# A change to a kernel

A Trainium2 kernel in raw Bass. Each change is traced through the code before it is run; then its result is given, and at the end why.

## The inputs

From the reference program:

~~~python
kernel_name = 'mk_prb_d1_jaxref_r4_5bc7a8'
_drawn_inputs = setup_inputs
def setup_inputs(seed: int=0):
    np.random.seed(seed)
    _w = jnp.asarray
    def _L0_attn_setup():
        import jax, jax.numpy as jnp
        import numpy as np
        D_MODEL = 256
        N_HEADS = 16
        D_HEAD = D_MODEL // N_HEADS
        WIN = 64
        NEG_INF = -1e+30
        def _band_mask(nb: int):
            ti = jnp.arange(WIN)[:, None]
            tj = jnp.arange(2 * WIN)[None, :]
            base = (tj >= ti + 1) & (tj <= ti + WIN)
            first = base & (tj >= WIN)
            rest = jnp.broadcast_to(base, (nb - 1, WIN, 2 * WIN))
            return jnp.concatenate([first[None], rest], axis=0)
        key = jax.random.key(seed)
        k1, k2, k3 = jax.random.split(key, 3)
        B, L = (4, 1024)
        x = jax.random.normal(k1, (B, L, D_MODEL), dtype=jnp.float32)
        w_qkv = jax.random.normal(k2, (D_MODEL, 3 * D_MODEL), dtype=jnp.float32) * (1.0 / np.sqrt(D_MODEL))
        w_out = jax.random.normal(k3, (D_MODEL, D_MODEL), dtype=jnp.float32) * (1.0 / np.sqrt(D_MODEL))
        return {'x': x, 'w_qkv': w_qkv, 'w_out': w_out}
    _L0_attn_in = _L0_attn_setup()
    def _L0_ffn_setup():
        import jax, jax.numpy as jnp
        import numpy as np
        E = 8
        K = 2
        CAP_FACTOR = 1.0
        key = jax.random.key(seed)
        k0, k1, k2, k3 = jax.random.split(key, 4)
        B, S, M, H = (4, 512, 256, 1024)
        x = jax.random.normal(k0, (B, S, M), jnp.float32)
        wg = jax.random.normal(k1, (M, E), jnp.float32) * 0.02
        w1 = jax.random.normal(k2, (E, M, H), jnp.float32) * 0.02
        b1 = jnp.zeros((E, H), jnp.float32)
        w2 = jax.random.normal(k3, (E, H, M), jnp.float32) * 0.02
        b2 = jnp.zeros((E, M), jnp.float32)
        return {'x': x, 'wg': wg, 'w1': w1, 'b1': b1, 'w2': w2, 'b2': b2}
    _L0_ffn_in = _L0_ffn_setup()
    _d = {'L0_attn_x': _L0_attn_in['x'], 'L0_attn_w_qkv': _L0_attn_in['w_qkv'], 'L0_attn_w_out': _L0_attn_in['w_out'], 'L0_ffn_wg': _L0_ffn_in['wg'], 'L0_ffn_w1': _L0_ffn_in['w1'], 'L0_ffn_b1': _L0_ffn_in['b1'], 'L0_ffn_w2': _L0_ffn_in['w2'], 'L0_ffn_b2': _L0_ffn_in['b2']}
    _x0 = _d['L0_attn_x']
    _d['L0_attn_x'] = jax.random.normal(jax.random.fold_in(jax.random.key(seed), 1), (4, 1024, 256), dtype=_x0.dtype)
    del _x0
    return _d
def setup_inputs(seed=0):
    import zlib
    import numpy as np
    out = dict(_drawn_inputs(seed))
    spreads = {'L0_ffn_b1': (0.0, 0.1), 'L0_ffn_b2': (0.0, 0.1)}
    factors = {}
    for name, (base, spread) in spreads.items():
        noise = np.random.default_rng([zlib.crc32(name.encode()), seed]).standard_normal(out[name].shape)
        drawn = base * np.exp(spread * noise) if base else spread * noise
        out[name] = jnp.asarray(drawn.astype(out[name].dtype))
    for name, factor in factors.items():
        out[name] = (out[name] * factor).astype(out[name].dtype)
    return out
~~~

## The kernel

This version passes the check below. Parts that the changes do not touch are left out, as marked.

~~~python
import concourse.bass as bass
from concourse import mybir
from contextlib import ExitStack
fp32 = mybir.dt.float32
fp32r = mybir.dt.float32r
bf16 = mybir.dt.bfloat16
u32 = mybir.dt.uint32
i32 = mybir.dt.int32
ALU = mybir.AluOpType
ACT = mybir.ActivationFunctionType
AX = mybir.AxisListType
P = 128
B, L, D = 4, 1024, 256
N = B * L
KD = D // P
NT = N // P
E, K, H = 8, 2, 1024
CAP = K * N // E
HC = H // P
ST = CAP // P
HALF = CAP // 2
NH, DH, WIN = 16, 16, 64
# ... lines 23 to 37 left out
def split_products(pe, out, pairs, n_start=True, n_stop=True):
    last, n = None, 3 * len(pairs)
    i = 0
    for lh, ll, rh, rl in pairs:
        for a, b in ((lh, rh), (lh, rl), (ll, rh)):
            last = pe.matmul(out, a, b, start=(n_start and i == 0), stop=(n_stop and i == n - 1))
            i += 1
    return last
def norm_phase(nc, m, x, xn_dram, wg, b1, w_qkv, w_out, w1):
    G, C = 4, 4
    TURNS = NT // (G * C)
    ctx = ExitStack()
    with ctx:
        sb = lambda n, s, d: ctx.enter_context(nc.sbuf_tensor(n, s, d))
        sem = lambda n: ctx.enter_context(nc.semaphore(n))
        ps = lambda n: ctx.enter_context(nc.psum_tensor(n, [P, 512], fp32))
# ... lines 54 to 57 left out
        total, gap, spread, gap2, mean, var, std, rstd, shift = (
# ... lines 59 to 70 left out
        T_OF = lambda n: n if n <= C else n - C
# ... lines 72 to 83 left out
        t_done, xT_done = sem("n_t_done"), sem("n_xT_done")
        lT_done, lT_copied, l_done, l_copied = sem("n_lT_done"), sem("n_lT_copied"), sem("n_l_done"), sem("n_l_copied")
        b1_t = sem("n_b1_t")
        xv = x.rearrange("b (t p) d -> p (b t) d", p=P)
# ... lines 88 to 90 left out
        def normalise(eng, n, tiles):
            i, c = n // C, n % C
            for j in tiles:
                eng.tensor_scalar(xnb[c][:, i * G + j, :], xin[c][:, i * G + j, :], mean[:, n, j:j + 1], rstd[:, n, j:j + 1],
                                  ALU.subtract, ALU.mult).then_inc(norm_done[c], 1)
        @block.sync
        def _(sp):
            for i in range(TURNS):
                for c in range(C):
                    t = (i * C + c) * G
                    sp.dma_start(xin[c][:, i * G:(i + 1) * G, :], xv[:, t:t + G, :]).then_inc(x_in[i * C + c], 16)
# ... lines 102 to 112 left out
        def _(pool):
            pool.memset(m.eye[:, :], 0.0).then_inc(made, 1)
# ... lines 115 to 119 left out
            for sign in (1, -1):
                pool.wait_ge(made, n)
                for first in range(2):
                    for s in range(2):
                        part = m.mask[s * WIN:(s + 1) * WIN, first, :]
# ... lines 125 to 140 left out
        def _(dve):
            def link(ins, value):
                ins.then_inc(chain, 1)
                dve.wait_ge(chain, value)
            def statistics(n):
                dve.wait_ge(x_in[n], 16)
                for j in range(G):
                    ins = dve.bn_stats(stats[:, n, j, :], xin[n % C][:, n // C * G + j, :])
# ... lines 149 to 161 left out
            def finish(q):
                pair = slice(2 * q, 2 * q + 2)
                dve.wait_ge(std_done, q + 1)
                dve.reciprocal(rstd[:, pair, :], std[:, pair, :]).then_inc(recip_done, 1)
# ... lines 166 to 190 left out
        def _(act):
# ... lines 192 to 202 left out
            def scaled(q):
                act.wait_ge(rstd_done, q + 1)
                for h in range(2):
                    n = 2 * q + h
                    i, c = n // C, n % C
                    for j in ON_ACT[q][h]:
                        act.activation(xnb[c][:, i * G + j, :], xin[c][:, i * G + j, :], ACT.Identity,
                                       scale=rstd[:, n, j:j + 1], bias=shift[:, n, j:j + 1]).then_inc(norm_done[c], 1)
            def logits_out(i):
                act.wait_ge(lT_done, i + 2)
                act.activation(lT[:, :], psL[:, :], ACT.Copy).then_inc(lT_copied, 1)
            def logits_in(i):
                act.wait_ge(l_done, i + 1)
                act.activation(m.logits[:, i * C * G:(i + 1) * C * G, :].rearrange("p (c j) e -> p j c e", c=C),
                               psX[:, :].rearrange("p (j c r) -> p j c r", j=G, c=C)[:, :, :, 0:E],
                               ACT.Copy).then_inc(l_copied, 1)
            roots(0)
            for n in range(TURNS * C):
# ... lines 221 to 227 left out
                for k in range(KD):
                    act.wait_ge(t_done, (i + 1) * TD + c * KD + k + 1)
                    act.activation(xT[:, T_OF(n), k, :], psT[c % 2 * 2 + k][:, :], ACT.Copy).then_inc(xT_done, 1)
# ... lines 231 to 235 left out
        def _(pe):
# ... lines 237 to 239 left out
            pe.sem_inc(t_done, TD)
# ... lines 241 to 243 left out
            for i in range(TURNS):
                for c in range(C):
                    pe.wait_ge(norm_done[c], G * (i + 1))
                    pe.wait_ge(xT_done, i * TD + KD * (c + 1))
                    for k in range(KD):
                        for j in range(G):
                            last = pe.transpose(psT[c % 2 * 2 + k][:, j * P:(j + 1) * P],
                                                xnb[c][:, i * G + j, k * P:(k + 1) * P], m.eye[:, :])
                        last.then_inc(t_done, 1)
                pe.wait_ge(xT_done, 4 + (i + 1) * TD)
                pe.wait_ge(lT_copied, i + 1)
                for k in range(KD):
                    for c in range(C):
                        last = pe.matmul(psL[32 * c:32 * c + E, :], wgs[:, k, :], xT[:, T_OF(i * C + c), k, :],
                                         start=(k == 0), stop=(k == KD - 1))
                last.then_inc(lT_done, 1)
                pe.wait_ge(lT_copied, i + 2)
                pe.wait_ge(l_copied, i + 1)
                for j in range(G):
                    last = pe.transpose(psX[:, j * P:(j + 1) * P], lT[:, j * P:(j + 1) * P], m.eye[:, :])
                last.then_inc(l_done, 1)
            pe.wait_ge(w_in, 16)
            pe.transpose(psB[:, 0:E * HC], raw_b1[:, :], m.eye[0:E * HC, 0:E * HC]).then_inc(b1_t, 1)
def route_phase(nc, m, xn_dram, w2, b2):
    C = K * NT
    ctx = ExitStack()
    with ctx:
        sb = lambda n, s, d: ctx.enter_context(nc.sbuf_tensor(n, s, d))
        sem = lambda n: ctx.enter_context(nc.semaphore(n))
        ps = lambda n: ctx.enter_context(nc.psum_tensor(n, [P, 512], fp32))
# ... lines 274 to 293 left out
        R = 16
# ... lines 295 to 301 left out
        UT, UL = L // 2 // P, L // 2
        xTh, xTl = m.xTh0, m.xTl0
        psA = [ps(f"r_psA{i}") for i in range(2)]
        item_done, item_free = sem("r_item_done"), sem("r_item_free")
# ... lines 306 to 323 left out
        def _(sp):
# ... lines 325 to 328 left out
            sp.wait_ge(item_free, 2 * 2 + UT)
            sp.wait_ge(pads, 1)
            sp.dma_start(m.vs0[0:WIN, 1:UT, :], m.va0[WIN:P, 0:UT - 1, :]).then_inc(m.shift_in, 16)
            sp.dma_start(m.vs0[WIN:P, :, :], m.va0[0:WIN, :, :]).then_inc(m.shift_in, 16)
        @block.gpsimd
        def _(pool):
# ... lines 335 to 349 left out
            for g in range(C // R):
# ... lines 351 to 353 left out
                for r in BY_POOL:
                    ins = pool.tensor_scalar(ohV[:, g % 2, r, 0, :], ohA[:, g % 2, r, :], float((g * R + r) % NT), 0.0,
                                             ALU.mult, ALU.add)
                ins.then_inc(hot_tile, 1)
        @block.scalar
        def _(act):
# ... lines 360 to 363 left out
            act.activation(m.wout_h[:, :, :], m.raw_out[:, :, :], ACT.Copy).then_inc(wout_high, 1)
            for n in range(4):
                act.wait_ge(item_done, n + 1)
                if n % 2 == 0:
                    for s in range(2):
                        ins = act.activation(m.q0[:, n // 2, :, s, :],
                                             psA[n % 2][:, :].rearrange("p (n t) -> p n t", t=WIN),
                                             ACT.Copy, scale=m.parity[:, s:s + 1])
                else:
                    ins = act.activation(m.k0[:, n // 2, WIN:WIN + UL], psA[n % 2][:, :], ACT.Copy)
                ins.then_inc(item_free, 1)
            for g in range(C // R):
# ... lines 376 to 383 left out
                act.activation(value_cols(m.va0[:, g, :]),
                               psA[g % 2][:, 0:D].rearrange("p (h s d) -> p h s d", s=2, d=DH), ACT.Copy).then_inc(item_free, 1)
        @block.tensor
        def _(pe):
# ... lines 388 to 392 left out
            for n in range(4):
                if n >= 2:
                    pe.wait_ge(item_free, n - 1)
# ... lines 396 to 400 left out
            for g in range(C // R):
                pe.wait_ge(item_free, 4 + g - 1)
# ... lines 403 to 406 left out
                for part in (hot_b, hot_tile, hot_place):
                    pe.wait_ge(part, g + 1)
                for r in range(R):
                    last = pe.matmul(tab_ps[:, 0:2 * E * ST], ohB[:, g % 2, :, r],
                                     ohV[:, g % 2, r, :, :].rearrange("p a c -> p (a c)"), start=False, stop=False)
                last.then_inc(hot_used, 1)
            pe.matmul(tab_ps[:, 0:2 * E * ST], zeros[:, :], zeros[:, :], start=False, stop=True).then_inc(tab_done, 1)
        @block.vector
        def _(dve):
            count = [0]
            def link(ins):
                count[0] += 1
                ins.then_inc(chain, 1)
                dve.wait_ge(chain, count[0])
# ... lines 421 to 425 left out
            ins = dve.tensor_tensor(shifted[:, :, :], m.logits[:, :, :], tokb(top[:, :]), ALU.subtract)
            ins.then_inc(sh_done, 1)
# ... lines 428 to 446 left out
            for e in range(E):
                ins = dve.tensor_tensor_scan(cum[:, :, e], keep[:, :], tot[:, :, e], 0.0, ALU.mult, ALU.add)
# ... lines 449 to 459 left out
            for g in range(C // R):
                if g >= 2:
                    dve.wait_ge(hot_used, g - 1)
                dve.tensor_tensor(ohA[:, g % 2, :, :], iota_a[:, :].unsqueeze(1).broadcast_to([P, R, E * ST]),
                                  along(abf[:, 0, :], g, slice(0, R)), ALU.is_equal).then_inc(hot_a, 1)
                dve.wait_ge(hot_a, g + 1)
                dve.tensor_tensor(ohV[:, g % 2, BY_DVE, 0, :], ohA[:, g % 2, BY_DVE, :],
                                  along(iota_t[:, :, :].rearrange("p k t -> p (k t)"), g, BY_DVE), ALU.mult)
                dve.tensor_tensor(ohB[:, g % 2, :, :], iota_b[:, :, :], wide(abf[:, 1, :], g, P), ALU.is_equal).then_inc(hot_b, 1)
            link(dve.tensor_scalar(valid[:, :], pos[:, :], float(CAP), None, ALU.is_lt))
            dve.tensor_tensor(m.gates[:, :], topv[:, :, :].rearrange("p k t -> p (k t)"), valid[:, :], ALU.mult)
            link(dve.tensor_tensor(kept[:, :], pos[:, :], valid[:, :], ALU.mult))
            link(dve.scalar_tensor_tensor(base[:, :], eid8[:, :, :].rearrange("p k t -> p (k t)"), float(CAP), kept[:, :],
                                          ALU.mult, ALU.add))
            link(dve.tensor_scalar(m.slots[:, :], base[:, :], float(E * CAP), None, ALU.add))
# ... lines 475 to 478 left out
            link(dve.scalar_tensor_tensor(m.token_of[:, :], tab_ps[:, 0:E * ST], float(P), tabp[:, :],
                                          ALU.mult, ALU.add))
def moe_phase(nc, m, xn_dram, w1, w2, y_dram):
    YR, FR = len(m.y_out), 4
    ctx = ExitStack()
    with ctx:
        sb = lambda n, s, d: ctx.enter_context(nc.sbuf_tensor(n, s, d))
        sem = lambda n: ctx.enter_context(nc.semaphore(n))
        ps = lambda n: ctx.enter_context(nc.psum_tensor(n, [P, 512], fp32))
# ... lines 488 to 495 left out
        psF = [ps(f"m_psF{i}") for i in range(4)]
        psY = [ps(f"m_psY{i}") for i in range(2)]
        psT = [ps(f"m_psT{i}") for i in range(2)]
# ... lines 499 to 502 left out
        t_done = sem("m_t_done")
# ... lines 504 to 522 left out
        def _(sp):
# ... lines 524 to 528 left out
            def body(e, last):
                if not last:
# ... lines 531 to 542 left out
        def _(pool):
            def gathers(e, first):
                rows = m.token_of if first else idx
                if not first:
                    alone(pool, t_done, e * TG)
                    pool.tensor_copy(idx[:, :], m.token_of[:, bass.ds(e * ST, ST)]).then_inc(idx_done, 1)
                    alone(pool, idx_done, e)
                for j in range(ST):
                    pool.indirect_dma_start(xg[j][:, :], None, xn_dram,
                                            bass.IndirectOffsetOnAxis(ap=rows[:, j:j + 1], axis=0))\
                        .then_inc(xg_in[j], 16)
            def split_w2(e, first):
                if not first:
# ... lines 556 to 570 left out
        def _(act):
            def w1_high(e):
                act.wait_ge(raw1_in, (e + 1) * 16)
                act.activation(w1h[:, :, :], raw1[:, :, :], ACT.Copy).then_inc(w1h_done, 1)
            def x_high(e, groups):
                for g in groups:
                    act.wait_ge(t_done, e * TG + g + 1)
                    act.activation(xh[:, g % KD, (g // KD) * HALF:(g // KD + 1) * HALF], psT[g % 2][:, :], ACT.Copy)\
# ... lines 579 to 581 left out
            def body(e, last):
# ... lines 583 to 593 left out
                if not last:
# ... lines 595 to 598 left out
        def _(dve):
# ... lines 600 to 603 left out
            def x_low(e, groups):
                for g in groups:
                    k, half = g % KD, g // KD
                    dve.wait_ge(xh_done, e * TG + g + 1)
                    dve.tensor_tensor(xl[:, k, half * HALF:(half + 1) * HALF], psT[g % 2][:, :],
                                      xh[:, k, half * HALF:(half + 1) * HALF].bitcast(fp32), ALU.subtract)\
                        .then_inc(xl_done, 1)
            def y_row(e, s):
                dve.wait_ge(y_done, (e + 1) * ST + s + 1)
                dve.wait_ge(y_out[s % YR], 16 * (ST // YR * e + s // YR + 1))
                dve.tensor_tensor(yb[:, s % YR:s % YR + 1, :], psY[s % 2][:, 0:D].unsqueeze(1),
                                  m.b2b[:, bass.ds(e, 1), :], ALU.add).then_inc(yb_done, 1)
# ... lines 616 to 621 left out
            def body(e, last):
# ... lines 623 to 628 left out
                for s in range(ST):
                    y_row(e, s)
                    if s == 1 and not last:
                        w1_low(e + 1)
                    if s in EARLY and not last:
# ... lines 634 to 636 left out
        def _(pe):
            def transposes(e, groups):
                for g in groups:
                    k, half = g % KD, g // KD
                    pe.wait_ge(xl_done, e * TG + g + 1)
                    for j in range(ST // 2):
                        if k == 0:
                            pe.wait_ge(xg_in[half * ST // 2 + j], (e + 1) * 16)
                        last = pe.transpose(psT[g % 2][:, j * P:(j + 1) * P],
                                            xg[half * ST // 2 + j][:, k * P:(k + 1) * P], m.eye[:, :])
                    last.then_inc(t_done, 1)
            pe.sem_inc(xl_done, 2)
            pe.sem_inc(y_done, ST)
            for j in range(ST // 2):
                pe.wait_ge(xg_in[j], 16)
                for k in range(KD):
                    last = pe.transpose(psT[k][:, j * P:(j + 1) * P], xg[j][:, k * P:(k + 1) * P], m.eye[:, :])
                    if j == ST // 2 - 1:
                        last.then_inc(t_done, 1)
            def body(e, last):
                pe.wait_ge(w1h_done, e + 1)
                pe.wait_ge(w1l_done, e + 1)
                for u in range(U):
                    half, c = u // HC, u % HC
                    if c == 0:
                        pe.wait_ge(xl_done, e * TG + 2 + KD * (half + 1))
                    pe.wait_ge(hl_done, e * U + u + 1)
                    cols = slice(half * HALF, (half + 1) * HALF)
# ... lines 665 to 671 left out
                for s in range(ST):
                    half, j = s // (ST // 2), s % (ST // 2)
                    if j == 0:
                        pe.wait_ge(hl_done, e * U + FR + HC * (half + 1))
                    pe.wait_ge(yb_done, e * ST + s + 1)
                    split_products(pe, psY[s % 2][:, 0:D],
                                   [(hh[:, half, c, j * P:(j + 1) * P], hl[:, half, c, j * P:(j + 1) * P],
                                     w2h[:, c, :], w2l[:, c, :]) for c in range(HC)]).then_inc(y_done, 1)
                    if s in EARLY and not last:
                        transposes(e + 1, (EARLY[s],))
            experts(pe, body)
def attention_phase(nc, m, x, xn_dram, y_dram, out):
    UT = L // 2 // P
    UL = UT * P
    UB = UL // WIN
    BLK = 4
    STEPS = NH // 2 * UB // BLK
    UNITS = B * 2
# ... lines 690 to 701 stand in the diff
    SHARE = [4, 0, 4, 4, 4, 4, 4, 4] + [3] * 8
    parts_at, done_at = [[] for _ in range(STEPS)], [[] for _ in range(STEPS)]
    at, spent = 0, 0
    for i, (kind, _) in enumerate(ITEMS):
        for part in range(PARTS[kind]):
            while at < STEPS - 1 and spent >= sum(SHARE[:at + 1]) - 1e-6:
                at += 1
            parts_at[at].append((i, part))
            spent += COST[kind]
        done_at[at].append(i)
    def present(w, i):
        return 0 < w if ITEMS[i][0] == "o" else w < UNITS - 1
    count, before = {}, [PRO // 2] * 2
    for w in range(UNITS + 1):
        for i in range(NI):
            if present(w, i):
                count[w, i] = before[i % 2]
                before[i % 2] += 1
    PR, PTR, YG = 8, 8, 4
    ctx = ExitStack()
    with ctx:
        sb = lambda n, s, d: ctx.enter_context(nc.sbuf_tensor(n, s, d))
        sem = lambda n: ctx.enter_context(nc.semaphore(n))
        ps = lambda n: ctx.enter_context(nc.psum_tensor(n, [P, 512], fp32))
# ... lines 726 to 731 stand in the diff
        vs = [m.vs0, sb("a_vs1", [P, UT, VW], fp32)]
        parity = m.parity
# ... lines 734 to 741 stand in the diff
        oTh = [sb(f"a_oTh{u}", [P, KD, UL], fp32r) for u in range(2)]
        oTl = [sb(f"a_oTl{u}", [P, KD, UL], fp32r) for u in range(2)]
# ... lines 744 to 753 stand in the diff
        x_high = sem("a_x_high")
        shift_in = m.shift_in
        halo_in = sem("a_halo_in")
# ... lines 757 to 765 stand in the diff
        yg_in = [sem(f"a_yg_in{i}") for i in range(YG)]
        scaled, acc = sem("a_scaled"), sem("a_acc")
        rr_dram = nc.dram_tensor("recip_scratch", (2, 2 * GRP, BLK * WIN), fp32, kind="Internal").ap()
        xnv = xn_dram.rearrange("(t p) d -> p t d", p=P)
        xv = x.rearrange("b (t p) d -> p (b t) d", p=P)
        ov = out.rearrange("b (t p) d -> p (b t) d", p=P)
        block = ctx.enter_context(nc.Block())
        def lagged(t, lag):
            return t - lag if 0 <= t - lag < ALL else None
# ... lines 775 to 782 stand in the diff
            w, i = n // (STEPS // GRP), n % (STEPS // GRP)
            return parts[w % 2][:, i // 2, (i % 2) * BLK * WIN:(i % 2 + 1) * BLK * WIN]
        @block.sync
        def _(sp):
            sp.sem_inc(xn_in, 32)
            sp.sem_inc(shift_in, 16)
            sp.dma_start(res[0][:, :, :], xv[:, 0:UT, :]).then_inc(res_in[0], 16)
            sp.dma_start(res[1][:, :, :], xv[:, UT:2 * UT, :]).then_inc(res_in[1], 16)
            def spread(n):
                r = n % 2
# ... lines 793 to 802 stand in the diff
                    .then_inc(rall_in[r], 16)
            def shifts(u):
                sp.dma_start(vs[u][0:WIN, 0:1, :], va[1 - u][WIN:P, UT - 1:UT, :]).then_inc(shift_in, 16)
                sp.dma_start(vs[u][0:WIN, 1:UT, :], va[u][WIN:P, 0:UT - 1, :]).then_inc(shift_in, 16)
                sp.dma_start(vs[u][WIN:P, :, :], va[u][0:WIN, :, :]).then_inc(shift_in, 16)
            def freed(w, last_two):
# ... lines 809 to 815 stand in the diff
                if not last:
# ... lines 817 to 840 stand in the diff
                sp.wait_ge(res_out[u], 16 * B)
        @block.gpsimd
        def _(pool):
            pool.memset(pad_cols(va[1]), 0.0).then_inc(pads, 1)
            for r in range(len(m.y_out)):
                pool.wait_ge(m.y_out[r], 16 * (E * ST // len(m.y_out) + 1))
# ... lines 847 to 853 stand in the diff
                    if n >= YG:
                        pool.wait_ge(acc, n - YG + 1)
                    c = k * NT + w * UT + tile
                    pool.indirect_dma_start(yg[n % YG][:, :], None, y_dram,
                                            bass.IndirectOffsetOnAxis(ap=m.slots[:, c:c + 1], axis=0))\
                        .then_inc(yg_in[n % YG], 16)
                g = lagged(t, LAG_YS)
                if g is not None and g % 2 == 0:
                    n, w, tile, k = row_of(g)
                    c = k * NT + w * UT + tile
                    pool.wait_ge(yg_in[n % YG], 16 * (n // YG + 1))
                    pool.tensor_scalar(yg[n % YG][:, :], yg[n % YG][:, :], m.gates[:, c:c + 1], 0.0, ALU.mult, ALU.add)\
                        .then_inc(scaled, 1)
                g = lagged(t, LAG_YA)
                if g is not None and g % 2 == 0:
                    n, w, tile, k = row_of(g)
                    if g % STEPS == 0:
                        pool.wait_ge(res_in[w % 2], 16 * (w // 2 + 1))
                    pool.wait_ge(scaled, n + 1)
                    if k == 1:
# ... lines 874 to 881 stand in the diff
        @block.scalar
        def _(act):
            for i in range(2):
                act.sem_inc(item_free[i], PRO // 2)
            act.sem_inc(x_high, KD)
            def read_item(w, i, kind, j):
                u, bank = (w + 1) % 2, i % 2
                if kind in "ko":
                    return
                if kind == "v" and j == 0:
                    act.wait_ge(shift_in, 48 * (w + 1))
                    if w > 0:
                        act.wait_ge(pv_done, w * (STEPS // GRP))
                act.wait_ge(item_done[bank], count[w, i] + 1)
# ... lines 896 to 913 stand in the diff
                    r = t % PR
                    for j in range(BLK):
                        act.wait_ge(max_done, t * BLK + j + 1)
                        e = pr[:, r, j, :]
                        act.activation(e, e, ACT.Exp, scale=-1.0, bias=nmax[:, r, j:j + 1],
                                       accum_out=sums[:, r, j:j + 1]).then_inc(exp_done, 1)
        @block.vector
        def _(dve):
            def add_out(w, i, j):
                u, bank = (w - 1) % 2, i % 2
                dve.wait_ge(acc, w * K * UT)
                dve.wait_ge(item_done[bank], count[w, i] + 1)
                dve.tensor_tensor(res[u][:, j, :], res[u][:, j, :], psA[bank][:, 0:D], ALU.add)\
                    .then_inc(item_free[bank], 1)
            def read_item(w, i, kind, j):
                u, bank = (w + 1) % 2, i % 2
                if kind == "x":
                    dve.wait_ge(x_high, (w + 1) * KD + j + 1)
                    dve.tensor_tensor(xTl[:, j, :], psA[bank][:, :], xTh[:, j, :].bitcast(fp32), ALU.subtract)\
                        .then_inc(item_free[bank], 1)
                elif kind == "k":
                    dve.wait_ge(item_done[bank], count[w, i] + 1)
# ... lines 936 to 973 stand in the diff
                    dve.wait_ge(rall_in[n % 2], 16 * (n // 2 + 1))
                    if n >= 2:
# ... lines 976 to 981 stand in the diff
        def _(pe):
            def product(w, i, parts):
                kind, j = ITEMS[i]
                bank, n = i % 2, count[w, i]
                begins = parts[0] == 0
                if begins:
                    pe.wait_ge(item_free[bank], n)
                if begins and kind == "x":
                    pe.wait_ge(xn_in, 16 * (w + 2))
                if begins and kind == "q" and j == 0:
                    pe.wait_ge(item_free[1 - bank], n)
                if begins and kind == "o" and j == 0:
                    pe.wait_ge(o_low, w * (STEPS // GRP))
                out_ps = psA[bank]
                tile = slice(j * P, (j + 1) * P)
                for part in parts:
                    if kind == "x":
                        last = pe.transpose(out_ps[:, part * P:(part + 1) * P], xnr[:, part, j * P:(j + 1) * P],
                                            m.eye[:, :])
                        continue
                    k, low_l, low_r = part // 3, part % 3 == 2, part % 3 == 1
                    cols = {"q": slice(j * P, (j + 1) * P), "k": slice(D + j * P, D + (j + 1) * P),
                            "v": slice(2 * D, 3 * D), "o": slice(0, D)}[kind]
                    wqkv = lambda low: (m.wqkv_l if low else m.wqkv_h)[:, k, cols]
                    xT = lambda low: xTl if low else xTh
                    if kind in "qk":
                        args = out_ps[:, :], wqkv(low_l), xT(low_r)[:, k, :]
                    elif kind == "v":
                        args = out_ps[:, 0:D], xT(low_l)[:, k, tile], wqkv(low_r)
                    else:
                        args = out_ps[:, 0:D], (oTl if low_l else oTh)[(w - 1) % 2][:, k, tile], \
                            (m.wout_l if low_r else m.wout_h)[:, k, cols]
                    last = pe.matmul(*args, start=part == 0, stop=part == 3 * KD - 1)
                if parts[-1] == PARTS[kind] - 1:
# ... lines 1016 to 1066 stand in the diff
                        blk = half * BLK + j
                        v = (va if blk % 2 else vs)[w % 2]
                        for s in range(2):
                            for c in range(GRP):
                                ins = pe.matmul(psO[32 * c:32 * (c + 1), j * WIN:(j + 1) * WIN],
                                                v[:, blk // 2, (mt * GRP + c) * VP + s * DH:][:, 0:2 * DH],
# ... lines 1073 to 1088 stand in the diff
    ctx = ExitStack()
    with ctx:
        sb = lambda n, s, d: ctx.enter_context(nc.sbuf_tensor(n, s, d))
        xn_dram = nc.dram_tensor("xn_scratch", (N, D), fp32, kind="Internal").ap()
        y_dram = nc.dram_tensor("y_scratch", (E * CAP, D), fp32, kind="Internal").ap()
        m = Mem()
        Mem.passed = ctx.enter_context(nc.semaphore("waits_passed"))
        m.eye = sb("eye", [P, P], fp32)
        m.mask = sb("mask", [P, 2, 2 * WIN], fp32)
        m.logits = sb("logits", [P, NT, E], fp32)
# ... lines 1099 to 1101 left out
        m.slots = sb("slots", [P, K * NT], u32)
# ... lines 1103 to 1107 left out
        m.q0 = sb("q0", [P, 2, tokens // WIN, 2, WIN], fp32)
        m.k0 = sb("k0", [P, 2, WIN + tokens], fp32)
        m.parity = sb("parity", [P, 2], fp32)
# ... lines 1111 to 1129 left out
def kernel(**inputs):
# ... lines 1131 to 1136 left out
    for name in _INS:
        a = _np.ascontiguousarray(inputs[name])
        arrays[f"in_{name}"] = a
        args.append(nc.dram_tensor(f"in_{name}", a.shape, _mybir.dt.from_np(a.dtype), kind="ExternalInput").ap())
    o = nc.dram_tensor("out_0", (B, L, D), fp32, kind="ExternalOutput").ap()
# ... lines 1142 to 1144 left out
~~~

## The check

Each version is built for the chip and then run in the instruction-level simulator with its race detector on. The run must end, and the outputs must be finite and agree with the reference within bounds. A version can fail by a data race, a semaphore race, a deadlock, NaN or inf, wrong values, a read of memory that it has not written, or a refusal by the build. The simulator fills memory that was never written with NaN and refuses most reads of bytes that still belong to an earlier tile.

## Change 1, to the kernel above

~~~diff
--- before.py
+++ after.py
@@ -690,12 +690,13 @@
     ALL = UNITS * STEPS
     GRP = 4
     GROUPS = ALL // GRP
-    LAG_I, LAG_RS, LAG_T, LAG_C, LAG_SC, LAG_V, LAG_M, LAG_H = 1, 2, 3, 4, 3, 5, 7, 8
-    LAG_YS, LAG_YA, LAG_L = 5, 6, 9
+    LAG_I, LAG_Q, LAG_RS, LAG_T, LAG_C, LAG_V, LAG_M, LAG_H = 1, 2, 2, 3, 3, 4, 8, 9
+    LAG_YS, LAG_YA, LAST = 5, 6, 10
     ITEMS = [("x", 0), ("x", 1), ("q", 0), ("k", 0), ("q", 1), ("k", 1)] + \
-        [("o", t) for t in range(UT)] + [("v", t) for t in range(UT)]
+        [("v", t) for t in range(UT)] + [("o", t) for t in range(UT)]
     NI = len(ITEMS)
-    O_FIRST = 2 + 2 * KD
+    V_FIRST = 2 + 2 * KD
+    O_FIRST = V_FIRST + UT
     PRO = NI - UT
     PARTS = {"x": UT, "q": 3 * KD, "k": 3 * KD, "o": 3 * KD, "v": 3 * KD}
     COST = {"x": 0.5, "q": 1, "k": 1, "o": 0.5, "v": 0.5}
@@ -726,6 +727,7 @@
         two = lambda n: [sem(f"{n}{i}") for i in range(2)]
         xnr = m.xnr
         xTh, xTl = sb("a_xTh", [P, KD, UL], fp32r), sb("a_xTl", [P, KD, UL], fp32r)
+        qp = sb("a_qp", [P, KD, UL], fp32)
         qz = [m.q0, sb("a_q1", [P, 2, UB, 2, WIN], fp32)]
         kT = [m.k0, sb("a_k1", [P, 2, WIN + UL], fp32)]
         va = [m.va0, sb("a_va1", [P, UT, VW], fp32)]
@@ -734,8 +736,8 @@
         pr = sb("a_p", [P, PR, BLK, P], fp32)
         nmax = sb("a_nmax", [P, PR, BLK], fp32)
         sums = sb("a_sums", [P, PR, BLK], fp32)
-        rsum = sb("a_rsum", [P, PR, BLK], fp32)
-        rrow = [sb(f"a_rrow{i}", [GRP * BLK, P], fp32) for i in range(2)]
+        rsum = sb("a_rsum", [P, 2 * GRP * BLK], fp32)
+        rrow = [sb(f"a_rrow{i}", [P, 2 * GRP * BLK], fp32) for i in range(2)]
         rall = [sb(f"a_rall{i}", [P, BLK * WIN], fp32) for i in range(2)]
         pT = sb("a_pT", [P, PTR, BLK, P], fp32)
         of = sb("a_o", [P, 2, BLK * WIN], fp32)
@@ -744,10 +746,8 @@
         res = [sb(f"a_res{u}", [P, UT, D], fp32) for u in range(2)]
         yg = [sb(f"a_yg{i}", [P, D], fp32) for i in range(YG)]
         psA = [ps("a_psA0"), ps("a_psA1")]
-        psS = [ps(f"a_psS{i}") for i in range(3)]
-        bank_of = (0, 1, 0, 2)
-        psR = psS[1]
-        psP = [ps("a_psP0"), ps("a_psP1")]
+        psS = [ps(f"a_psS{i}") for i in range(GRP)]
+        psP = ps("a_psP")
         psO = ps("a_psO")
         xn_in = sem("a_xn_in")
         item_done, item_free = two("a_item_done"), two("a_item_free")
@@ -757,9 +757,10 @@
         pads = sem("a_pads")
         s_done = sem("a_s_done")
         max_done, exp_done, rsum_done = (sem(f"a_{n}") for n in ("max", "exp", "rsum"))
-        row_done, row_out = sem("a_row"), sem("a_row_out")
+        row_out = sem("a_row_out")
         rr_in, rall_in = two("a_rr_in"), two("a_rall_in")
-        t_done, pT_done = two("a_t_done"), two("a_pT_done")
+        t_done, pT_done = sem("a_t_done"), sem("a_pT_done")
+        q_done = sem("a_q_done")
         pv_done = sem("a_pv_done")
         o_full, o_high, o_low = (sem(f"a_o_{n}") for n in ("full", "high", "low"))
         res_in, res_out = two("a_res_in"), two("a_res_out")
@@ -775,8 +776,8 @@
         def group_at(t, lag):
             g = lagged(t, lag)
             return g // GRP if g is not None and g % GRP == GRP - 1 else None
-        def ended(t):
-            g = lagged(t, LAG_I)
+        def ended(t, lag=LAG_I):
+            g = lagged(t, lag)
             return [] if g is None else \
                 [(g // STEPS, i) + ITEMS[i] for i in done_at[g % STEPS] if present(g // STEPS, i)]
         def o_cols(parts, n):
@@ -793,10 +794,11 @@
                 sp.wait_ge(row_out, n + 1)
                 if n >= 2:
                     sp.wait_ge(rall_in[r], 16 * (n // 2))
-                rr = rr_dram[r].rearrange("(c s) (j t) -> s c j t", s=2, j=BLK)
-                for s in range(2):
-                    sp.dma_start(rr[s], rrow[r][:, s * WIN:(s + 1) * WIN]).then_inc(rr_in[r], 16)
-                sp.wait_ge(rr_in[r], 32 * (n // 2 + 1))
+                to = rr_dram[r].rearrange("(c s) (j h t) -> c j s h t", s=2, j=BLK, t=32)
+                for q in range(4):
+                    rows = slice(32 * q + GRP * BLK * r, 32 * q + GRP * BLK * (r + 1))
+                    sp.dma_start(to[:, :, q // 2, q % 2, :], rrow[r][rows, :]).then_inc(rr_in[r], 16)
+                sp.wait_ge(rr_in[r], 64 * (n // 2 + 1))
                 if n >= 2:
                     sp.wait_ge(o_full, n - 1)
                 sp.dma_start(rall[r][:, :], rr_dram[r].unsqueeze(1).broadcast_to([2 * GRP, DH, BLK * WIN]))\
@@ -809,7 +811,7 @@
                 for i in last_two:
                     sp.wait_ge(item_free[i % 2], count[w, i] + 1)
             def store(w):
-                freed(w + 1, (O_FIRST + UT - 2, O_FIRST + UT - 1))
+                freed(w + 1, (NI - 2, NI - 1))
                 sp.dma_start(ov[:, w * UT:(w + 1) * UT, :], res[w % 2][:, :, :]).then_inc(res_out[w % 2], 16)
             for w in range(UNITS):
                 u, first, last = w % 2, w == 0, w == UNITS - 1
@@ -817,24 +819,25 @@
                     if not first:
                         sp.wait_ge(s_done, w * STEPS)
                     sp.dma_start(kT[1 - u][:, :, 0:WIN], kT[u][:, :, UL:UL + WIN]).then_inc(halo_in, 16)
+                if w > 1:
+                    store(w - 2)
                 if w < UNITS - 2:
                     sp.wait_ge(item_done[1], count[w, 1] + 1)
                     sp.dma_start(xnr[:, :, :], xnv[:, (w + 2) * UT:(w + 3) * UT, :]).then_inc(xn_in, 16)
                 if not first:
                     spread(4 * w - 1)
+                if w > 1:
+                    sp.wait_ge(res_out[u], 16 * (w // 2))
+                    sp.dma_start(res[u][:, :, :], xv[:, w * UT:(w + 1) * UT, :]).then_inc(res_in[u], 16)
                 spread(4 * w)
                 spread(4 * w + 1)
-                if not first:
-                    store(w - 1)
-                spread(4 * w + 2)
-                if not first and not last:
-                    sp.wait_ge(res_out[1 - u], 16 * ((w + 1) // 2))
-                    sp.dma_start(res[1 - u][:, :, :], xv[:, (w + 1) * UT:(w + 2) * UT, :]).then_inc(res_in[1 - u], 16)
                 if not last:
-                    freed(w, (NI - 2, NI - 1))
+                    freed(w, (O_FIRST - 2, O_FIRST - 1))
                     if first:
                         sp.wait_ge(pads, 1)
                     shifts(1 - u)
+                spread(4 * w + 2)
+            store(UNITS - 2)
             spread(GROUPS - 1)
             store(UNITS - 1)
             for u in range(2):
@@ -847,7 +850,7 @@
             def row_of(g):
                 i = g % STEPS // 2
                 return g // 2, g // STEPS, i // K, i % K
-            for t in range(ALL + LAG_L + 1):
+            for t in range(ALL + LAST):
                 g = lagged(t, 0)
                 if g is not None and g % 2 == 0:
                     n, w, tile, k = row_of(g)
@@ -874,8 +877,18 @@
                         pool.wait_ge(acc, n)
                     pool.tensor_tensor(res[w % 2][:, tile, :], res[w % 2][:, tile, :], yg[n % YG][:, :], ALU.add)\
                         .then_inc(acc, 1)
-                n = group_at(t, LAG_L)
+                for w, i, kind, j in ended(t, LAG_Q):
+                    if kind == "q":
+                        pool.wait_ge(item_free[i % 2], count[w, i] + 1)
+                        for s in range(2):
+                            ins = pool.tensor_scalar(qz[(w + 1) % 2][:, j, :, s, :],
+                                                     qp[:, j, :].rearrange("p (n t) -> p n t", n=UB),
+                                                     parity[:, s:s + 1], 0.0, ALU.mult, ALU.add)
+                        ins.then_inc(q_done, 1)
+                n = group_at(t, LAG_H)
                 if n is not None:
+                    pool.wait_ge(o_full, n + 1)
+                    pool.tensor_copy(o_cols(oTh, n), of[:, n % 2, :]).then_inc(o_high, 1)
                     pool.wait_ge(o_high, n + 1)
                     pool.tensor_tensor(o_cols(oTl, n), of[:, n % 2, :], o_cols(oTh, n).bitcast(fp32), ALU.subtract)\
                         .then_inc(o_low, 1)
@@ -896,18 +909,13 @@
                 if kind == "x":
                     act.activation(xTh[:, j, :], psA[bank][:, :], ACT.Copy).then_inc(x_high, 1)
                 elif kind == "q":
-                    for s in range(2):
-                        ins = act.activation(qz[u][:, j, :, s, :], psA[bank][:, :].rearrange("p (n t) -> p n t", n=UB),
-                                             ACT.Copy, scale=parity[:, s:s + 1])
-                    ins.then_inc(item_free[bank], 1)
+                    if w > 0:
+                        act.wait_ge(q_done, KD * (w - 1) + j + 1)
+                    act.activation(qp[:, j, :], psA[bank][:, :], ACT.Copy).then_inc(item_free[bank], 1)
                 else:
                     act.activation(value_cols(va[u][:, j, :]), psA[bank][:, 0:D].rearrange("p (h s d) -> p h s d", s=2, d=DH),
                                    ACT.Copy).then_inc(item_free[bank], 1)
-            for t in range(ALL + LAG_H + 1):
-                n = group_at(t, LAG_H)
-                if n is not None:
-                    act.wait_ge(o_full, n + 1)
-                    act.activation(o_cols(oTh, n), of[:, n % 2, :], ACT.Copy).then_inc(o_high, 1)
+            for t in range(ALL + LAST):
                 for w, i, kind, j in ended(t):
                     read_item(w, i, kind, j)
                 if t < ALL:
@@ -936,38 +944,19 @@
                     dve.tensor_copy(kT[u][:, j, WIN:WIN + UL], psA[bank][:, :]).then_inc(item_free[bank], 1)
                 elif kind == "o":
                     add_out(w, i, j)
-            for t in range(ALL + LAG_M + 1):
+            dve.memset(rsum[:, :], 1.0).then_inc(rsum_done, 1)
+            for t in range(ALL + LAST):
                 if t < ALL:
                     r = t % PR
                     if t >= PR:
-                        dve.wait_ge(t_done[t % 2], (t - PR) // 2 + 1)
+                        dve.wait_ge(t_done, t - PR + 1)
                     alone(dve, s_done, t + 1)
                     for j in range(BLK):
                         band = 1 if t % (2 * STEPS) < STEPS and t // GRP % 2 == 0 and j == 0 else 0
                         dve.tensor_tensor_reduce(
-                            out=pr[:, r, j, :], in0=psS[bank_of[t % 4]][:, j * P:(j + 1) * P],
+                            out=pr[:, r, j, :], in0=psS[t % GRP][:, j * P:(j + 1) * P],
                             in1=m.mask[:, band, :], scale=-(DH ** -0.5), scalar=BIG,
                             op0=ALU.add, op1=ALU.min, accum_out=nmax[:, r, j:j + 1]).then_inc(max_done, 1)
-                n = group_at(t, LAG_RS)
-                if n is not None:
-                    slots = slice(n % 2 * GRP, (n % 2 + 1) * GRP)
-                    dve.wait_ge(exp_done, (n + 1) * GRP * BLK)
-                    dve.reciprocal(rsum[:, slots, :], sums[:, slots, :]).then_inc(rsum_done, 1)
-                n = group_at(t, LAG_SC)
-                if n is not None:
-                    dve.wait_ge(row_done, n + 1)
-                    if n >= 2:
-                        dve.wait_ge(rr_in[n % 2], 32 * (n // 2))
-                    dve.tensor_copy(rrow[n % 2][:, :], psR[0:GRP * BLK, 0:P]).then_inc(row_out, 1)
-                g = lagged(t, LAG_C)
-                if g is not None:
-                    dve.wait_ge(t_done[g % 2], g // 2 + 1)
-                    if g >= PTR:
-                        dve.wait_ge(pv_done, (g - PTR) // GRP + 1)
-                    dve.tensor_copy(pT[:, g % PTR, :, :].rearrange("p c q -> p (c q)"), psP[g % 2][:, :])\
-                        .then_inc(pT_done[g % 2], 1)
-                for w, i, kind, j in ended(t):
-                    read_item(w, i, kind, j)
                 n = group_at(t, LAG_M)
                 if n is not None:
                     dve.wait_ge(pv_done, n + 1)
@@ -976,6 +965,27 @@
                         dve.wait_ge(o_low, n - 1)
                     dve.tensor_tensor(of[:, n % 2, :], psO[:, 0:BLK * WIN], rall[n % 2][:, :], ALU.mult)\
                         .then_inc(o_full, 1)
+                n = group_at(t, LAG_RS)
+                if n is not None:
+                    half = n % 2
+                    if n == 0:
+                        dve.wait_ge(rsum_done, 1)
+                    dve.wait_ge(exp_done, (n + 1) * GRP * BLK)
+                    dve.reciprocal(rsum[:, half * GRP * BLK:(half + 1) * GRP * BLK].rearrange("p (c j) -> p c j", j=BLK),
+                                   sums[:, half * GRP:(half + 1) * GRP, :]).then_inc(rsum_done, 1)
+                    dve.wait_ge(rsum_done, n + 2)
+                    if n >= 2:
+                        dve.wait_ge(rr_in[half], 64 * (n // 2))
+                    dve.transpose(rrow[half][:, :], rsum[:, :]).then_inc(row_out, 1)
+                g = lagged(t, LAG_C)
+                if g is not None:
+                    dve.wait_ge(t_done, g + 1)
+                    if g >= PTR:
+                        dve.wait_ge(pv_done, (g - PTR) // GRP + 1)
+                    dve.tensor_copy(pT[:, g % PTR, :, :].rearrange("p c q -> p (c q)"), psP[:, :])\
+                        .then_inc(pT_done, 1)
+                for w, i, kind, j in ended(t):
+                    read_item(w, i, kind, j)
             for i in range(O_FIRST, O_FIRST + UT):
                 add_out(UNITS, i, ITEMS[i][1])
         @block.tensor
@@ -1016,51 +1026,51 @@
                     last.then_inc(item_done[bank], 1)
             for i in range(2):
                 pe.sem_inc(item_done[i], PRO // 2)
-            def scores(t):
-                w, u, s = t // STEPS, t // STEPS % 2, t % STEPS
-                if s == 0:
-                    for i in (O_FIRST - 2, O_FIRST - 1):
-                        pe.wait_ge(item_free[i % 2], i // 2 + 1 if w == 0 else count[w - 1, i] + 1)
+            def scores(n):
+                w, u, i = n * GRP // STEPS, n * GRP // STEPS % 2, n % (STEPS // GRP)
+                if i == 0:
+                    if w > 0:
+                        pe.wait_ge(q_done, KD * w)
+                    for k in ((V_FIRST - 2, V_FIRST - 1) if w == 0 else (V_FIRST - 3, V_FIRST - 1)):
+                        pe.wait_ge(item_free[k % 2], k // 2 + 1 if w == 0 else count[w - 1, k] + 1)
                     if w > 0:
                         pe.wait_ge(halo_in, 16 * w)
-                if t > 0:
-                    pe.wait_ge(max_done, (t - 1) * BLK)
-                mt, half = s // (2 * GRP), s // GRP % 2
+                if n > 0:
+                    pe.wait_ge(max_done, n * GRP * BLK)
+                mt, half = i // 2, i % 2
                 for j in range(BLK):
                     blk = half * BLK + j
-                    for i in range(2):
-                        c = (s + i) % GRP
+                    for c in range(GRP):
                         rows = slice(32 * c, 32 * c + 32)
-                        ins = pe.matmul(psS[bank_of[(t + i) % 4]][:, j * P:(j + 1) * P],
+                        ins = pe.matmul(psS[c][:, j * P:(j + 1) * P],
                                         qz[u][rows, mt, blk, :, :].rearrange("p s t -> p (s t)"),
                                         kT[u][rows, mt, blk * WIN:blk * WIN + 2 * WIN], start=True, stop=True)
                         if j == BLK - 1:
                             ins.then_inc(s_done, 1)
             scores(0)
-            for t in range(ALL + LAG_V + 1):
-                n = group_at(t, LAG_SC)
-                if n is not None:
-                    pe.wait_ge(rsum_done, n + 1)
-                    pe.wait_ge(max_done, min(t, ALL) * BLK)
-                    pe.transpose(psR[0:GRP * BLK, 0:P],
-                                 rsum[:, n % 2 * GRP:(n % 2 + 1) * GRP, :].rearrange("p c j -> p (c j)"), m.eye[:, :])\
-                        .then_inc(row_done, 1)
+            for t in range(ALL + LAST):
                 g = lagged(t, LAG_T)
                 if g is not None:
                     pe.wait_ge(exp_done, (g + 1) * BLK)
-                    if g >= 2:
-                        pe.wait_ge(pT_done[g % 2], g // 2)
+                    if g > 0:
+                        pe.wait_ge(pT_done, g)
                     for j in range(BLK):
-                        ins = pe.transpose(psP[g % 2][:, j * P:(j + 1) * P], pr[:, g % PR, j, :], m.eye[:, :])
-                    ins.then_inc(t_done[g % 2], 1)
+                        ins = pe.transpose(psP[:, j * P:(j + 1) * P], pr[:, g % PR, j, :], m.eye[:, :])
+                    ins.then_inc(t_done, 1)
+                if t < ALL:
+                    for i in range(NI):
+                        parts = [part for item, part in parts_at[t % STEPS] if item == i]
+                        if parts and present(t // STEPS, i):
+                            product(t // STEPS, i, parts)
+                if t % GRP == GRP - 1 and t + 1 < ALL:
+                    scores((t + 1) // GRP)
                 n = group_at(t, LAG_V)
                 if n is not None:
                     w, s = n * GRP // STEPS, n * GRP % STEPS
                     mt, half = s // (2 * GRP), s // GRP % 2
                     if s == 0:
                         pe.wait_ge(shift_in, 48 * (w + 1))
-                    for i in (0, 1):
-                        pe.wait_ge(pT_done[i], (n + 1) * GRP // 2)
+                    pe.wait_ge(pT_done, (n + 1) * GRP)
                     if n > 0:
                         pe.wait_ge(o_full, n)
                     for j in range(BLK):
@@ -1073,16 +1083,6 @@
                                                 pT[:, (n * GRP + c) % PTR, j, s * WIN:(s + 1) * WIN],
                                                 start=s == 0, stop=s == 1)
                     ins.then_inc(pv_done, 1)
-                if t < ALL:
-                    for i in range(NI):
-                        parts = [part for item, part in parts_at[t % STEPS] if item == i]
-                        if parts and present(t // STEPS, i):
-                            product(t // STEPS, i, parts)
-                if t % 2 == 0 and t + 2 < ALL:
-                    n = group_at(t, LAG_SC)
-                    if n is not None:
-                        pe.wait_ge(row_out, n + 1)
-                    scores(t + 2)
             for i in range(O_FIRST, O_FIRST + UT):
                 product(UNITS, i, range(3 * KD))
 def build(nc, x, w_qkv, w_out, wg, w1, b1, w2, b2, out):
~~~

### Trace

1. Inventory of the diff.
 - Lags change, with `LAG_Q` and `LAST=10` new. `ITEMS` puts v before o, so `V_FIRST=6`, `O_FIRST=10`.
 - `qp` is new, `rsum` becomes [P,32] and `rrow` [P,32].
 - PSUM becomes `psS` x4, `psP` x1. `t_done` and `pT_done` become single, `q_done` is new, `row_done` goes.
 - `ended` takes a lag. `spread` sends four DMAs, `rr_in` counts 64.
 - SP order of store, res load, shifts and spreads changes.
 - Pool builds `qz` from `qp` and writes `oTh`. ACT writes `qp` and loses the `oTh` copy.
 - DVE gains a memset and a block transpose and reorders M, RS, C.
 - PE scores run per group. Transposes use one bank. Products and scores precede PV.

2. Space. PSUM is 2+4+1+1 = 8 banks, as before. SBUF adds `qp` 2·512·4 = 4096 B and drops 2·384 B of `rrow`: a small growth. The total cannot be formed from the printed lines.

3. Schedule numbers: STEPS=16, UNITS=8, ALL=128, GROUPS=32. x0 and x1 finish in step 0. Then q0 ends at 3, k0 at 4, q1 at 6, k1 at 7, v0..v3 at 8..11, o0..o3 at 12..15. Banks alternate by `i % 2`. `count` starts at 5, matching `PRO // 2` = 5.

4. Can x1 of a new unit deadlock? PE iteration 16w+16 waits `item_free[1]` from o3, read by DVE in its iteration 16w+16. Before that read DVE needs `s_done` 16w+17 (scores issued at PE 16w+15) and C, which needs `t_done` from the T block of PE 16w+16, printed before the products. Groups M and RS fall at t%4 = 3 and 1, not here. The chain advances.

5. Scores. `scores(n)` is issued at t=4n-1 and waits `max_done` 16n, i.e. all earlier maxima. DVE issues max at the head of iteration 4n-1, needing `scores(n-1)`. Bank `psS[c]` is written only by row tile c, so no bank gets two row tiles, which the Trainium skill (PSUM) forbids at once. `s_done` rises in order c=0..3, and t=4n+c reads bank c after 4n+c+1.

6. Who orders `qz`? ACT writes `qp[:, j]` after `q_done >= 2(w-1)+j+1`, exactly the pool read of the previous unit. Pool waits `item_free[0] >= count+1`, then writes `qz[(w+1)%2]`. Its last readers, the scores of unit w-1, precede the q product on PE. Scores of unit w wait `q_done >= 2w`: w=1 needs 2, w=7 needs 14, the final total. Only the second pool instruction increments; each Q7 core takes its queue in order, and completion needs all eight. Pool reads SBUF only.

7. k and halo. For w>0 items 3 and 5 are both bank 1; their counts cover the DVE copies of `kT`. The halo DMA at SP w reads `kT[u]`; the preceding `freed(w-1, (8, 9))` waits v3 in bank 1, later than k1. The next overwrite of that tile follows scores that wait `halo_in`.

8. Reciprocals. The memset increments `rsum_done` to 1; n=0 waits for it; the transpose waits n+2. So all 32 columns are written before the first read. The other half is 1.0 or an old reciprocal and its rows are not sent. A blockwise transpose (Trainium skill, VectorE: 32×32 blocks) gives row 32q+16r+4c+j, column t = query 32q+t. The DMA puts it at `to[c, j, q//2, q%2, t]`, i.e. s=q//2, offset 64j+32h+t: the layout `rall` wants. Source [16,32] and target [4,4,32] both hold 512 elements. `sums` slots 4·half.. match `t % PR`. ACT reuses them at t=4n+8, after a max that DVE issues behind the reciprocal of iteration 4n+5.

9. Is `rrow` or `rr_dram` overwritten early? Four DMAs add 64 to `rr_in[r]`. The transpose for n=2 waits 64, n=31 waits 960. SP waits `rall_in[r]` 16·(n//2) before rewriting DRAM. Both close.

10. Single `psP`. PE transposes g at iteration g+3 after `pT_done >= g`; DVE copies g at its iteration g+3, after PE. PE g+1 comes one iteration later. No cycle, no bank conflict. `pr` reuse waits `t_done >= t-7`. PV n at PE 4n+7 waits `pT_done` 4n+4 (DVE 4n+6) and `o_full` n, which is M of group n-1 at DVE 4n+7, issued ahead of C. That M needs `pv_done` n from PE 4n+3.

11. SP against DVE. M(n) runs at DVE 4n+11.
 - `spread(4w+2)` sits behind v3, freed at ACT 16w+12, and row_out at DVE 16w+13; it is needed at 16w+19.
 - `spread(4w+3)` sits behind `store(w-1)` (o3 read at DVE 16w+16), x1 at PE 16w+16 and row_out at DVE 16w+17; it is needed at 16w+23.
 - At the end, `store(6)` needs DVE 128, `spread(31)` row_out at 129, M(31) at 135. Each comes earlier.

12. Residuals. `store(w-2)` at SP w waits o2 and o3 of unit w-1, which add into `res[(w-2)%2]`. The load of `res[u]` waits `res_out[u] >= 16*(w//2)`, and w=2 gives 16 after one store. Pool first uses it at t=16w+6 and waits `res_in`. Four stores per parity give the final 64.

13. `va`, `vs`. ACT at v0 waits `pv_done` 4w (PE 16w+3) and `shift_in` 48(w+1). Shifts of SP w follow `freed(w, (8, 9))`, hence v3 and PV of unit w-1.

14. `oTh` on Pool. Copy, wait on its own `o_high`, then subtract, at 4n+12; group 4w-1 ends at pool 16w+8, before o0 at PE 16w+12 under `o_low >= 4w`. The old reader of `oTh[w%2]` finished before DVE read o3 at 16w, which precedes M(4w) at 16w+11 in DVE order; Pool waits `o_full`. `of` reuse waits `o_low` n-1, covering both pool reads. Last group: 124+3+9 = 136, inside range(138).

15. Shared semaphores. `item_free[0]` increments come from ACT and DVE, but each product waits the previous count, so v2 (ACT) precedes o0 (DVE), and o2 precedes x0. `q_done`, `rsum_done` and `row_out` each have one incrementing engine.

16. Weighing: no chain breaks. The riskiest new accesses are the full-width transpose of `rsum`, closed by the memset and `dve.wait_ge(rsum_done, n + 2)`, and Pool's writes to `qz`, closed by `pe.wait_ge(q_done, KD * w)`. Residual risk is in left-out lines and builder rules for the transpose. The forecast is a pass.

Verdict before the run: it passes the check (chance of passing: 83 in 100).

### Result

The version failed with a semaphore race.

~~~text
SemaphoreRace: SP (I-2550) increments semaphore 185:a_halo_in from 16 to 32 and is not ordered after PE (I-6786)'s wait for it >= 16, which can be met by SP (I-2517) (incremented it to 16) and also by this update: on hardware the wait may pass after either.
~~~

## Trying a fix

The message says SP's second halo DMA raises `a_halo_in` from 16 to 32 without being ordered after PE's wait for 16. That wait is in `scores(4)`, w=1. At w=1 SP waits `s_done` 16, but `scores(0)` to `scores(3)` give 4 increments each, so 16 is reached before PE's wait. Before the change, SP's last `freed` waited for v2 and v3, finished at the unit's end, after the next unit's `scores` had begun. The new `ITEMS` order ends v3 at step 11, while `scores(4)` is issued at t=15, and `freed(w, (O_FIRST - 2, O_FIRST - 1))` no longer orders it. A repair must place the increment after PE's wait; `s_done` at `w * STEPS + 1` does so at the DMA itself. The printed waits on `xn_in`, `shift_in`, `rr_in`, `rall_in` and `res_in` show no like gap.

~~~diff
--- before.py
+++ after.py
@@ -818,5 +818,5 @@
                 if not last:
                     if not first:
-                        sp.wait_ge(s_done, w * STEPS)
+                        sp.wait_ge(s_done, w * STEPS + 1)
                     sp.dma_start(kT[1 - u][:, :, 0:WIN], kT[u][:, :, UL:UL + WIN]).then_inc(halo_in, 16)
                 if w > 1:
~~~

Increment 16w+1 of `s_done` comes from `scores(4 * w)`, behind PE's wait for `halo_in` 16w, so SP's next increment follows that wait. The old protection of unit w-1's reads remains. No cycle arises: `scores(4 * w)` needs only the halo of SP w-1, and the new halo is needed a unit later, at PE 16w+15. The last use waits for 97, below the total of 128. Left over is a second fault that the early stop hid, perhaps around Pool or the block transpose. Chance of passing: 82 in 100.

The patched version passed the check.

The run confirms that the wait for `w * STEPS + 1` cures the race, without a deadlock; the patched version was not run on a chip. It gives up an overlap: SP's halo DMA and what follows it now wait for unit w's first scores. "A repair must place the increment after PE's wait" is too strict: a wait of SP for `halo_in` at `16 * w` before its next halo DMA would order the increment after the counted one, and would also do. Two halo semaphores used in turn would be another repair. Neither was run. "needs only the halo of SP w-1" holds among halo DMAs; `scores(4 * w)` also waits for `q_done`, `item_free` and `max_done`.

## Why change 1 failed

The rule that decides the case: an increment that a wait for at least a count did not count is safe when it is ordered after the wait, or after the increments that the wait counted. Otherwise it races where the wait can also be met by it in place of a counted one. SP does not wait for its earlier halo DMA either, so in the changed kernel neither order holds.

The passing kernel had the same `s_done` wait. There v was last in `ITEMS`, and `freed(w, (NI - 2, NI - 1))` supplied that order through v3's product.

On a chip, the Trainium skill's DMA page says two DMAs sharing a semaphore can fill each other's count. Nothing else waits for the first DMA, so stale halo keys are possible, though the long gap makes them unlikely (not run).

The trace in hindsight. Step 15 is incomplete. What it states about `item_free`, `q_done`, `rsum_done` and `row_out` holds, but for the last three it asked only for "one incrementing engine", and it never listed `halo_in`. One issuing engine does not order two DMAs' increments against another engine's wait.

Step 7 looked at the halo for data only: "The next overwrite of that tile follows scores that wait `halo_in`". It did not ask what holds the next increment behind that wait. The numbers of steps 3 and 5, where v3 ends at step 11 and `scores(n)` is issued at t=4n-1, were enough to answer it.

Step 16's "no chain breaks" and its choice of the riskiest accesses therefore do not cover the reported fault. The patched version left the rest of the schedule as traced, and it passed.

To carry over. When items are reordered or score issue is regrouped, take each DMA semaphore reused across units and find the wait that places increment k+1 after the consumer's wait for k, or after the increments which that wait counts. Here, a threshold met by the last group before that consumer wait did neither.
